# A change to a kernel

A Trainium2 kernel in Tile. Each change is traced through the code before it is run; then its result is given, and at the end why.

## The inputs

From the reference program:

~~~python
kernel_name = 'mk_adaln_attn_ffn_d1_seqx_r4_3b4c06'
~~~

The reference program's inputs, by name, type and shape:

~~~text
x: float32 [32, 64, 1024]
itok_B_0_2: int32 [32]
itok_B_0_7: int32 [32]
L0_cond_W: float32 [1024, 1024]
L0_cond_lora_A: float32 [5, 1024, 32]
L0_cond_lora_B_w: float32 [1024, 32]
L0_attn_w_qkv: float32 [1536, 1024]
L0_attn_b_qkv: float32 [1536]
L0_attn_w_o: float32 [1024, 1024]
L0_attn_b_o: float32 [1024]
L0_cond2_W: float32 [1024, 1024]
L0_cond2_Wr: float32 [8, 1024]
L0_cond2_A: float32 [8, 16, 1024]
L0_cond2_B: float32 [8, 1024, 16]
L0_ffn_W_base: float32 [1024, 1024]
L0_ffn_b_base: float32 [1024]
L0_ffn_W_router: float32 [8, 1024]
L0_ffn_A: float32 [8, 16, 1024]
L0_ffn_B: float32 [8, 1024, 16]
~~~

## The kernel

This version passes the check below.

~~~python
import math
from contextlib import ExitStack
import numpy as np
import concourse.bacc as bacc
import concourse.bass as bass
import concourse.tile as tile
from concourse import mybir
from concourse._compat import with_exitstack
from concourse.bass_utils import run_bass_kernel_spmd
F32 = mybir.dt.float32
I32 = mybir.dt.int32
AF = mybir.ActivationFunctionType
ALU = mybir.AluOpType
AX = mybir.AxisListType
P = 128
D = 1024
KC = D // P
B, S = 32, 64
T = B * S
HD, NH, NKV = 32, 32, 8
E, R = 8, 16
NL, LR = 5, 32
TH = T // 2
BH = TH // S
NT = TH // P
NS = TH // 512
BS = 512 // S
WG = 256
NQ = D + 2 * NKV * HD
NF = D + E * R + E
SCALE = 1.0 / math.sqrt(HD)
_C = {}
_n = 0
for _name, _w in (
    ("ident", P),
    ("cos", S),
    ("sin", S),
    ("mask", S),
    ("parts", 2 * E),
    ("stack", P),
    ("em8", E),
    ("label", 1),
):
    _C[_name] = slice(_n, _n + _w)
    _n += _w
NCONST = _n
def constants():
    c = np.zeros((P, NCONST), np.float32)
    p = np.arange(P)
    c[:, _C["ident"]] = np.eye(P)
    inv = np.float32(1.0) / np.float32(10000.0) ** (np.arange(0, HD, 2, dtype=np.float32) / np.float32(HD))
    ang = np.arange(S, dtype=np.float32)[None, :] * inv.astype(np.float32)[(p % HD) // 2][:, None]
    c[:, _C["cos"]] = np.cos(ang)
    c[:, _C["sin"]] = np.sin(ang) * np.where(p % 2 == 0, -1.0, 1.0)[:, None]
    c[:, _C["mask"]] = np.where(np.arange(S)[None, :] <= (p % S)[:, None], 0.0, -1e20)
    c[:, _C["parts"]] = (p % 32)[:, None] == np.arange(2 * E)[None, :]
    c[:, _C["stack"]] = (p % LR)[:, None] == (p % LR)[None, :]
    c[:, _C["em8"]] = np.arange(E) - E
    c[:, _C["label"]] = (p // LR)[:, None]
    return c
@with_exitstack
def block_kernel(ctx: ExitStack, tc: tile.TileContext, a, out: bass.AP):
    nc = tc.nc
    PSUM = bass.MemoryType.PSUM
    const = ctx.enter_context(tc.tile_pool(name="const", bufs=1))
    xp = ctx.enter_context(tc.tile_pool(name="xp", bufs=1))
    wp = ctx.enter_context(tc.tile_pool(name="wp", bufs=2))
    scratch = ctx.enter_context(tc.tile_pool(name="scratch", bufs=1, space=bass.MemoryType.DRAM))
    tp = ctx.enter_context(tc.tile_pool(name="tp", bufs=11))
    sm = ctx.enter_context(tc.tile_pool(name="sm", bufs=4))
    psum = ctx.enter_context(tc.tile_pool(name="psum", bufs=5, space=PSUM))
    def ps_tile(name):
        return psum.tile([P, 512], F32, tag="ps", name=name)
    def group_bank(name):
        return psum.tile([P, 512], F32, tag="bank", name=name, bufs=3)
    def tmp(name):
        return tp.tile([P, 512], F32, tag="t", name=name)
    def small(name):
        return sm.tile([P, NT, E], F32, tag="small", name=name, bufs=12)
    def resident(name, shape):
        t = const.tile(shape, F32, tag=name, name=name)
        nc.sync.dma_start(t, a[name])
        return t
    cst = const.tile([P, NCONST], F32, tag="consts", name="consts")
    ident, parts = cst[:, _C["ident"]], cst[:, _C["parts"]]
    stack = cst[:, _C["stack"]]
    cos, sin = cst[:, _C["cos"]], cst[:, _C["sin"]]
    mask = cst[:, _C["mask"]]
    em8, labelc = cst[:, _C["em8"]], cst[:, _C["label"]]
    lab_i = const.tile([P, B], I32, tag="lab_i", name="lab_i")
    nc.gpsimd.dma_start(lab_i, a["labels"].partition_broadcast(P))
    lang_i = const.tile([P, B // 2], I32, tag="lang_i", name="lang_i")
    for j in range(2):
        nc.gpsimd.dma_start(lang_i[j * S : (j + 1) * S, :], a["langs"][j].partition_broadcast(S))
    def load_x(hf, then=None):
        t = [xp.tile([P, TH], F32, tag=f"x{kc}", name=f"x{kc}_{hf}") for kc in range(KC)]
        for kc in range(KC):
            nc.sync.dma_start(t[kc], a["xT"][kc, :, hf * TH : (hf + 1) * TH])
            if then is not None:
                then(kc)
        return t
    in_order = ctx.enter_context(ExitStack())
    in_order.enter_context(tc.manual_schedule(engines={mybir.EngineType.SP}))
    a1_first = wp.tile([P, KC, NL * LR], F32, tag="w", name="a1_0")
    nc.sync.dma_start(a1_first[:, :2], a["a1"][:, :2])
    x_first = load_x(0, lambda kc: kc == 0 and nc.sync.dma_start(a1_first[:, 2:], a["a1"][:, 2:]))
    nc.sync.dma_start(cst, a["consts"])
    biases = resident("biases", [P, 10 + 2 * KC])
    bqk, bo, bb = biases[:, 0:10], biases[:, 10 : 10 + KC], biases[:, 10 + KC :]
    bv = const.tile([P, NKV * HD], F32, tag="bv", name="bv")
    nc.gpsimd.dma_start(bv, a["bv"].partition_broadcast(P))
    lab = const.tile([P, B], F32, tag="lab", name="lab")
    nc.vector.tensor_copy(lab, lab_i)
    wrap = const.tile([P, B], F32, tag="wrap", name="wrap")
    nc.vector.tensor_scalar(wrap, lab, 0.0, float(NL), ALU.is_lt, ALU.mult)
    nc.vector.tensor_add(lab, lab, wrap)
    nc.vector.tensor_scalar(lab, lab, 0.0, float(NL - 1), ALU.max, ALU.min)
    pick = const.tile([P, B], F32, tag="pick", name="pick")
    nc.vector.tensor_scalar(pick, lab, labelc, 0.5, ALU.is_equal, ALU.mult)
    pick4 = const.tile([P, B], F32, tag="pick4", name="pick4")
    nc.vector.tensor_scalar(pick4, lab, float(NL - 1), 0.5, ALU.is_equal, ALU.mult)
    lang = const.tile([P, B // 2], F32, tag="lang", name="lang")
    nc.vector.tensor_copy(lang, lang_i)
    nc.vector.tensor_scalar(lang, lang, float(E), None, ALU.subtract)
    lbias = const.tile([P, B // 2, E], F32, tag="lbias", name="lbias")
    nc.vector.tensor_tensor(
        lbias,
        em8.unsqueeze(1).to_broadcast([P, B // 2, E]),
        lang.unsqueeze(2).to_broadcast([P, B // 2, E]),
        ALU.is_equal,
    )
    nc.vector.tensor_scalar(lbias, lbias, 5.0, None, ALU.mult)
    H = KC // 2
    def by_sequence(m):
        return m.rearrange("p (b t) -> p b t", t=S)
    def weight_sums(w, name, s=None):
        h = w.shape[1] // 2
        a11, a12 = w[:, :h, :P], w[:, h:, :P]
        a21, a22 = w[:, :h, P:], w[:, h:, P:]
        if s is None:
            s = wp.tile([P, 4, h, P], F32, tag="s", name=f"s_{name}")
        nc.gpsimd.tensor_add(s[:, 0], a21, a22)
        nc.gpsimd.tensor_sub(s[:, 1], s[:, 0], a11)
        nc.gpsimd.tensor_sub(s[:, 2], a11, a21)
        nc.gpsimd.tensor_sub(s[:, 3], a12, s[:, 1])
        return s
    def column_sums(t, b, cols):
        b11, b12, b21, b22 = b(0, 0), b(0, 1), b(1, 0), b(1, 1)
        t1, t2, t3, t4 = (cols(x) for x in t)
        nc.vector.tensor_sub(t1, b12, b11)
        nc.vector.tensor_sub(t2, b22, t1)
        nc.vector.tensor_sub(t3, b22, b12)
        nc.vector.tensor_sub(t4, b21, t2)
    class Columns:
        def __init__(self, b, n, h, tiles):
            self.b, self.n, self.h, self.tiles = b, n, h, tiles
        def make(self, kc):
            whole = len(self.b(kc, 0).shape) == 2
            column_sums(
                [t[kc] for t in self.tiles],
                lambda i, c: self.b(i * self.h + kc, c),
                lambda t: t[:, : self.n] if whole else by_sequence(t),
            )
        def __call__(self, j, kc):
            return self.tiles[j][kc][:, : self.n]
    def columns(name, pool, b, n, h=H):
        tiles = [pool.tile([P, h, 512], F32, tag=f"sum{j}", name=f"sum{j}_{name}") for j in range(4)]
        return Columns(b, n, h, [[t[:, kc, :] for kc in range(h)] for t in tiles])
    def all_column_sums(name, pool, b, n):
        t = columns(name, pool, b, n)
        for kc in range(H):
            t.make(kc)
        return t
    class Group:
        def __init__(self, name, w, s, t, out, extra=None, known=None, bank=group_bank, late=False):
            self.name, self.out, self.extra, self.known, self.late = name, out, extra, known, late
            self.n, self.b, self.new = t.n, t.b, bank
            h = self.h = w.shape[1] // 2
            self.weights = {"11": w[:, :h, :P], "12": w[:, h:, :P], "22": w[:, h:, P:]}
            for j in range(4):
                self.weights[f"s{j + 1}"] = s[:, j]
            self.t = t
        def right(self, x, kc):
            if x[0] == "t":
                return self.t(int(x[1]) - 1, kc)
            return self.b((int(x[0]) - 1) * self.h + kc, int(x[1]) - 1)
        def bank(self, x):
            return self.new(f"{self.name}_{x}")[:, : self.n]
        def sum(self, x):
            return tmp(f"{self.name}_{x}")[:, : self.n]
        tail = None
        def mult(self, ps, left, right, first=False):
            for kc in range(self.h):
                nc.tensor.matmul(
                    ps,
                    self.weights[left][:, kc, :],
                    self.right(right, kc),
                    start=first and kc == 0,
                    stop=kc == self.h - 1,
                    skip_group_check=True,
                )
            if self.tail is not None:
                lhs, rhs = self.tail(left, right)
                nc.tensor.matmul(ps, lhs, rhs, start=False, stop=True, skip_group_check=True)
        def more(self, ps, r, c):
            if self.extra is not None:
                for lhs, rhs in self.extra(r, c):
                    nc.tensor.matmul(ps, lhs, rhs, start=False, stop=True, skip_group_check=True)
        def tell(self, r, c, add):
            if self.known is not None:
                self.known(r, c, add)
        def p1(self):
            self.x, self.add10 = self.bank("x"), self.sum("p1")
            self.mult(self.x, "11", "11", True)
            nc.scalar.copy(self.add10, self.x)
            self.tell(1, 0, self.add10)
        def p6(self):
            self.y, self.add01 = self.bank("y"), self.sum("u1")
            self.mult(self.y, "s2", "t2", True)
            nc.vector.tensor_add(self.add01, self.y, self.add10)
            self.tell(0, 1, self.add01)
        def p5(self):
            self.z = self.bank("z")
            self.mult(self.z, "s1", "t1", True)
            if not self.late:
                self.more(self.z, 1, 1)
        def p7(self):
            self.mult(self.y, "s3", "t3")
            self.add11 = self.sum("u2")
            nc.vector.tensor_add(self.add11, self.y, self.add10)
            self.tell(1, 1, self.add11)
        def out11(self):
            self.out(1, 1, self.z, self.add11)
        def p2(self):
            self.mult(self.x, "12", "21")
            if not self.late:
                self.out00()
        def out00(self):
            self.more(self.x, 0, 0)
            self.out(0, 0, self.x, None)
        def p3(self):
            self.mult(self.z, "s4", "22")
            self.more(self.z, 0, 1)
            self.out(0, 1, self.z, self.add01)
        def p4(self):
            self.mult(self.y, "22", "t4")
            if not self.late:
                self.out10()
        def out10(self):
            self.more(self.y, 1, 0)
            self.out(1, 0, self.y, self.add10)
        def main(self):
            for step in (self.p1, self.p6, self.p5, self.p7, self.out11, self.p2, self.p3, self.p4):
                step()
        def early(self):
            for step in (self.p1, self.p2, self.p6, self.p5, self.p7, self.out11, self.p4, self.p3):
                step()
        def without_extra(self):
            for step in (self.p1, self.p6, self.p5, self.p7, self.p2, self.p4):
                step()
        def with_extra(self):
            self.more(self.z, 1, 1)
            self.out11()
            self.out00()
            self.p3()
            self.out10()
    class RankGroup(Group):
        def __init__(self, name, w, s, t, out, rank):
            super().__init__(name, w, s, t, out, late=True)
            self.rank = rank
        def rows(self, ps, r, c, at):
            lhs, rhs = self.rank(r, c, slice(at * LR, (at + 1) * LR))
            nc.tensor.matmul(ps, lhs, rhs, start=False, stop=True, skip_group_check=True)
        def together(self):
            for at, (ps, r, c) in enumerate(((self.x, 0, 0), (self.y, 1, 0), (self.z, 1, 1))):
                self.rows(ps, r, c, at)
            self.out11()
            self.out(0, 0, self.x, None)
        def p4(self):
            self.mult(self.y, "22", "t4")
            self.out(1, 0, self.y, self.add10)
        def p3(self):
            self.mult(self.z, "s4", "22")
            self.rows(self.z, 0, 1, 3)
            self.out(0, 1, self.z, self.add01)
        def main(self):
            for step in (self.p1, self.p6, self.p5, self.p7, self.p2, self.together, self.p4, self.p3):
                step()
    def load_w(from_, name):
        w = wp.tile([P, KC, WG], F32, tag="w", name=f"w_{name}")
        nc.sync.dma_start(w, from_)
        return w
    hp = ctx.enter_context(tc.tile_pool(name="hp", bufs=2))
    def ranks(hf, x, a1=None):
        if a1 is None:
            a1 = wp.tile([P, KC, NL * LR], F32, tag="w", name=f"a1_{hf}")
            nc.sync.dma_start(a1, a["a1"])
        low = hp.tile([P, TH], F32, tag="hw", name=f"low_{hf}")
        halves = [slice(s * 512, (s + 1) * 512) for s in range(NS)]
        hps = [ps_tile(f"h1_{hf}_{s}") for s in range(NS)]
        hps4 = [ps_tile(f"h14_{hf}_{s}") for s in range(NS)]
        for k4 in range(0, KC, 4):
            for kc in range(k4, k4 + 4):
                for s, cols in enumerate(halves):
                    nc.tensor.matmul(
                        hps[s], a1[:, kc, :P], x[kc][:, cols], start=(kc == 0), stop=(kc == KC - 1)
                    )
            for s, cols in enumerate(halves):
                for j in range(4):
                    nc.tensor.matmul(
                        hps4[s][j * LR : (j + 1) * LR],
                        a1[:, k4 + j, P:],
                        x[k4 + j][:, cols],
                        start=(k4 == 0),
                        stop=(k4 > 0),
                    )
        for s, cols in enumerate(halves):
            more = tmp(f"low4_{hf}_{s}")
            for d, ps, pk in ((low[:, cols], hps[s], pick), (more, hps4[s], pick4)):
                b0 = hf * BH + s * BS
                nc.vector.tensor_tensor(
                    by_sequence(d),
                    by_sequence(ps),
                    pk[:, b0 : b0 + BS].unsqueeze(2).to_broadcast([P, BS, S]),
                    ALU.mult,
                )
            nc.vector.tensor_add(more, low[:, cols], more)
            ps = ps_tile(f"low_{hf}_{s}")
            nc.tensor.matmul(ps, stack, more, start=True, stop=True)
            nc.scalar.copy(low[:, cols], ps)
        return low
    low_first = ranks(0, x_first, a1_first)
    cqkv = scratch.tile([P, KC, NQ], F32, tag="cqkv", name="cqkv")
    cffn = scratch.tile([P, KC, NF], F32, tag="cffn", name="cffn")
    b1q = const.tile([P, NQ], F32, tag="b1q", name="b1q")
    b1d = const.tile([P, 5, P], F32, tag="b1d", name="b1d")
    b2s = scratch.tile([P, NF], F32, tag="b2s", name="b2s")
    wos = scratch.tile([P, 8, 4, 2, P], F32, tag="wos", name="wos")
    def differences(dst, src, n):
        v = src[:, : n * 2 * P].rearrange("p (g r o) -> p g r o", r=2, o=P)
        nc.gpsimd.tensor_sub(dst, v[:, :, 0, :], v[:, :, 1, :])
    with tc.tile_pool(name="gen", bufs=1) as gen:
        def low_rows(name, low, right, n, dst):
            for at in range(0, n, 512):
                m = min(512, n - at)
                ps = ps_tile(f"{name}_{at}")
                for kc in range(KC):
                    nc.tensor.matmul(
                        ps[:, :m], low[:, kc, :], right[:, kc, at : at + m],
                        start=kc == 0, stop=kc == KC - 1,
                    )
                rows = tmp(f"{name}o_{at}")
                nc.scalar.copy(rows[:, :m], ps[:, :m])
                nc.scalar.dma_start(dst[:, at : at + m], rows[:, :m])
        def rank_rows(name, low, right, n, dst):
            for at in range(0, n, 512):
                ps = ps_tile(f"{name}_{at}")
                for n, kc in enumerate((0, 4, 1, 5, 2, 6, 3, 7)):
                    g = n % 4 * LR
                    nc.tensor.matmul(
                        ps[g : g + LR], low[:, kc, :], right[:, kc, at : at + 512],
                        start=n < 4, stop=n >= 4,
                    )
                rows = tmp(f"{name}o_{at}")
                nc.scalar.copy(rows, ps)
                ps = ps_tile(f"{name}s_{at}")
                nc.tensor.matmul(ps, stack, rows, start=True, stop=True)
                nc.scalar.copy(dst[:, at : at + 512], ps)
        def multiply(name, inner, right, n, dst, at, diagonal=False, more=None, first=None):
            h = n // 2
            def b(kc, c):
                return right[:, kc, c * h : (c + 1) * h]
            t = all_column_sums(name, gen, b, h)
            for g in range(4):
                w = first if g == 0 and first is not None else load_w(a[inner][g], f"{name}{g}")
                def out(r, c, ps, add, g=g):
                    o = tmp(f"{name}{g}{r}{c}")[:, :h]
                    if add is None:
                        nc.scalar.copy(o, ps)
                    else:
                        nc.vector.tensor_add(o, ps, add)
                    if diagonal and r == c:
                        d = o[:, g * P : (g + 1) * P]
                        nc.vector.tensor_add(d, d, ident)
                    nc.scalar.dma_start(dst[:, g + r * H, at + c * h : at + (c + 1) * h], o)
                group = Group(f"{name}{g}", w, weight_sums(w, f"{name}{g}"), t, out)
                if g == 0:
                    group.early()
                else:
                    group.main()
                if more is not None:
                    more(g, w)
        wq = gen.tile([P, KC, D], F32, tag="right", name="wq")
        wkv = gen.tile([P, KC, NQ - D], F32, tag="wkv", name="wkv")
        w3 = gen.tile([P, KC, D], F32, tag="right", name="w3")
        w3x = gen.tile([P, KC, NF - D], F32, tag="w3x", name="w3x")
        w = load_w(a["w1"][0], "cq0")
        b1 = gen.tile([P, KC, LR], F32, tag="b1", name="b1")
        nc.sync.dma_start(b1, a["b1"])
        for kc in (0, 4, 1, 5, 2, 6, 3, 7):
            nc.sync.dma_start(wq[:, kc, :], a["wqkv"][:, kc, :D])
        rank_rows("b1q", b1, wq, D, b1q)
        def load_kv(g, w):
            if g == 1:
                nc.sync.dma_start(wkv, a["wqkv"][:, :, D:])
        multiply("cq", "w1", wq, D, cqkv, 0, more=load_kv, first=w)
        rank_rows("b1kv", b1, wkv, NQ - D, b1q[:, D:])
        differences(b1d, b1q, 5)
        def load_w3(g, w):
            if g == 1:
                nc.sync.dma_start(w3, a["w3"][:, :, :D])
                nc.sync.dma_start(w3x, a["w3"][:, :, D:])
        multiply("ckv", "w1", wkv, NQ - D, cqkv, D, more=load_w3)
        b2 = gen.tile([P, KC, P], F32, tag="w_os", name="b2")
        nc.sync.dma_start(b2, a["b2"])
        low_rows("b2f", b2, w3, D, b2s)
        low_rows("b2x", b2, w3x, NF - D, b2s[:, D:])
        def narrow(g, w):
            for r in range(2):
                ps = ps_tile(f"cx{g}{r}")
                for kc in range(KC):
                    nc.tensor.matmul(
                        ps[:, : NF - D], w[:, kc, r * P : (r + 1) * P], w3x[:, kc, :],
                        start=kc == 0, stop=kc == KC - 1,
                    )
                o = tmp(f"cx{g}{r}")[:, : NF - D]
                nc.scalar.copy(o, ps[:, : NF - D])
                nc.scalar.dma_start(cffn[:, g + r * H, D:], o)
            for n in range(2 * g, 2 * g + 2):
                wo = gen.tile([P, H, WG], F32, tag="w_os", name=f"w_os{n}")
                nc.sync.dma_start(wo, a["wo"][n % 4, :, n // 4 * H : (n // 4 + 1) * H, :])
                s = gen.tile([P, 4, 2, P], F32, tag="s_os", name=f"s_os{n}")
                weight_sums(wo, None, s)
                nc.gpsimd.dma_start(wos[:, n], s)
        multiply("cf", "w2", w3, D, cffn, 0, diagonal=True, more=narrow)
    in_order.close()
    late = {}
    def load_late():
        late["logits"] = const.tile([P, KC, 32], F32, tag="wr", name="wr")
        nc.gpsimd.memset(late["logits"], 0.0)
        nc.sync.dma_start(late["logits"][:, :, :E], a["wr2"])
        nc.sync.dma_start(late["logits"][:, :, E : 2 * E], cffn[:, :, NF - E :])
    def gates_of(n, hf, lgv, more):
        nm = f"r{n}_{hf}"
        def wide(v):
            return v.unsqueeze(2).to_broadcast([P, NT, E])
        def one(name):
            return sm.tile([P, NT], F32, tag="one", name=f"{name}{nm}", bufs=10)
        em = em8.unsqueeze(1).to_broadcast([P, NT, E])
        l1 = small(f"l1{nm}")
        nc.vector.tensor_add(l1, lgv, more)
        def first_max(lv, k):
            m = one(f"m{k}")
            nc.vector.tensor_reduce(m, lv, AX.X, ALU.max)
            eq = small(f"eq{k}{nm}")
            nc.vector.tensor_tensor(eq, lv, wide(m), ALU.is_equal)
            nc.vector.tensor_mul(eq, eq, em)
            i = one(f"i{k}")
            nc.vector.tensor_reduce(i, eq, AX.X, ALU.min)
            oh = small(f"oh{k}{nm}")
            nc.vector.tensor_tensor(oh, em, wide(i), ALU.is_equal)
            return m, oh
        m1, oh1 = first_max(l1, 1)
        l2 = small(f"l2{nm}")
        nc.vector.scalar_tensor_tensor(l2, oh1, -3e38, l1, ALU.mult, ALU.add)
        m2, oh2 = first_max(l2, 2)
        e = one("e")
        nc.vector.tensor_sub(e, m2, m1)
        nc.scalar.activation(e, e, AF.Exp)
        g1 = one("g1")
        nc.vector.tensor_scalar(g1, e, 0.5, 0.5, ALU.mult, ALU.add)
        nc.vector.reciprocal(g1, g1)
        g2 = one("g2")
        nc.vector.tensor_mul(g2, g1, e)
        nc.vector.tensor_mul(oh1, oh1, wide(g1))
        nc.vector.tensor_mul(oh2, oh2, wide(g2))
        nc.vector.tensor_add(oh1, oh1, oh2)
        gates = late["pool"].tile([P, NT, E, R], F32, tag="gates", name=f"gates{nm}")
        nc.gpsimd.tensor_copy(gates, oh1.unsqueeze(3).to_broadcast([P, NT, E, R]))
        return gates
    def scaled(n, hf, h, gates):
        nm = f"r{n}_{hf}"
        both = hp.tile([P, TH], F32, tag="hw", name=f"hw{nm}")
        hw = [both[:, s * 512 : (s + 1) * 512] for s in range(NS)]
        for s in range(NS):
            gp = ps_tile(f"gp{nm}_{s}")
            for i in range(4):
                nc.tensor.transpose(
                    gp[:, i * P : (i + 1) * P],
                    gates[:, s * 4 + i, :, :].rearrange("p e r -> p (e r)"),
                    ident,
                )
            gs = tmp(f"gs{nm}_{s}")
            nc.scalar.copy(gs, gp)
            nc.vector.tensor_mul(hw[s], h[s], gs)
        return hw
    def scoped(name, bufs=1, side="left"):
        return pools.enter_context(tc.tile_pool(name=name, bufs=bufs, side=side, reuse_waits="tile"))
    for hf in range(2):
        x = x_first if hf == 0 else load_x(hf)
        def x_half(kc, c, x=x):
            return x[kc].rearrange("p (b c t) -> p b c t", c=2, t=S)[:, :, c, :]
        pools = ExitStack()
        act = scoped(f"act{hf}")
        ep = scoped(f"e{hf}", 8)
        attention, pools = pools, ExitStack()
        xt = all_column_sums(f"x{hf}", scoped(f"sums_x{hf}"), x_half, 512)
        low = low_first if hf == 0 else ranks(hf, x)
        def low_half(c, low=low):
            return low.rearrange("p (b c t) -> p b c t", c=2, t=S)[:, :, c, :]
        q = act.tile([P, 2, BH, 4, S], F32, tag="q", name=f"q_{hf}")
        k = act.tile([P, 2, BH, S], F32, tag="k", name=f"k_{hf}")
        v = act.tile([P, NT, NKV * HD], F32, tag="v", name=f"v_{hf}")
        def rope(oc, s, raw):
            bs = slice(s, BH, 2)
            dst = q[:, oc // 4, bs, oc % 4, :] if oc < KC else k[:, oc - KC, bs, :]
            c3 = cos.unsqueeze(1).to_broadcast([P, BS, S])
            s3 = sin.unsqueeze(1).to_broadcast([P, BS, S])
            t2 = tmp(f"t2_{hf}_{oc}_{s}")
            rv, t2v = by_sequence(raw), by_sequence(t2)
            nc.vector.stream_shuffle(t2, raw, [i ^ 1 for i in range(32)])
            nc.gpsimd.tensor_mul(rv, rv, c3)
            nc.vector.tensor_mul(t2v, t2v, s3)
            nc.vector.tensor_add(dst, rv, t2v)
        def qk_pair(g):
            w = load_w(cqkv[:, :, g * WG : (g + 1) * WG], f"qk{hf}{g}")
            def out(r, c, ps, add):
                oc = 2 * g + r
                raw = tmp(f"raw_{hf}_{oc}_{c}")
                bias = bqk[:, oc : oc + 1]
                if add is None:
                    nc.scalar.activation(raw, ps, AF.Identity, bias=bias)
                else:
                    nc.vector.scalar_tensor_tensor(raw, ps, bias, add, ALU.add, ALU.add)
                rope(oc, c, raw)
            def rank(r, c, rows):
                b = b1d[rows, g, :] if (r, c) == (0, 1) else b1q[rows, (2 * g + r) * P : (2 * g + r + 1) * P]
                return b, low_half(c)[rows]
            return RankGroup(f"qk{hf}{g}", w, weight_sums(w, f"qk{hf}{g}"), xt, out, rank)
        def v_tile(t):
            ps = ps_tile(f"v_{hf}_{t}")
            for kc in range(KC):
                nc.tensor.matmul(
                    ps[:, :WG], x[kc][:, t * P : (t + 1) * P], wv[:, kc, :], start=(kc == 0), stop=False
                )
            nc.tensor.matmul(
                ps[:, :WG], low[:LR, t * P : (t + 1) * P], b1q[:LR, 5 * WG :], start=False, stop=True
            )
            nc.vector.tensor_add(v[:, t, :], ps[:, :WG], bv)
        def scores(u):
            g, b0 = u // 4, u % 4 * 4
            sc = [ps_tile(f"sc_{hf}_{u}_{j}") for j in range(4)]
            for n in range(8):
                mp, b = n // 4, b0 + n % 4
                for j in range(4):
                    rows = slice(j * HD, (j + 1) * HD)
                    nc.tensor.matmul(
                        sc[j][:, n * S : (n + 1) * S],
                        q[rows, g, b, 2 * mp : 2 * mp + 2, :].rearrange("p m t -> p (m t)"),
                        k[rows, g, b, :],
                        start=True,
                        stop=True,
                    )
            return sc
        units = {}
        def per_key(v):
            return v.rearrange("p (n t) -> p n t", t=S)
        def wide(v):
            return v.unsqueeze(2).to_broadcast([P, 8, S])
        def masked(u):
            units[u] = []
            for j, sc in enumerate(scores(u)):
                e = ep.tile([P, 512], F32, tag="e", name=f"e_{hf}_{u}_{j}")
                nc.vector.tensor_add(
                    per_key(e), per_key(sc), mask.unsqueeze(1).to_broadcast([P, 8, S])
                )
                units[u].append(e)
        def maxima(u, js=range(4)):
            for j in js:
                ev = per_key(units[u][j])
                top = sm.tile([P, 8], F32, tag="top", name=f"top_{hf}_{u}_{j}", bufs=6)
                nc.vector.tensor_reduce(top, ev, AX.X, ALU.max)
                nc.gpsimd.tensor_sub(ev, ev, wide(top))
        def normalised(u):
            for e in units[u]:
                nc.scalar.activation(e, e, AF.Exp, scale=SCALE)
            for two in range(2):
                tot = sm.tile([P, 2, 8], F32, tag="tot", name=f"tot_{hf}_{u}_{two}", bufs=4)
                es = [per_key(e) for e in units[u][2 * two : 2 * two + 2]]
                for i in range(2):
                    nc.vector.tensor_reduce(tot[:, i], es[i], AX.X, ALU.add)
                nc.vector.reciprocal(tot, tot)
                for i in range(2):
                    nc.gpsimd.tensor_mul(es[i], es[i], wide(tot[:, i]))
        def turned(u):
            turned = []
            for j, e in enumerate(units.pop(u)):
                pt = ps_tile(f"pt_{hf}_{u}_{j}")
                for n in range(4):
                    nc.tensor.transpose(pt[:, n * P : (n + 1) * P], e[:, n * P : (n + 1) * P], ident)
                ws = wsp.tile([P, 512], F32, tag="ws", name=f"ws_{hf}_{u}_{j}")
                nc.scalar.copy(ws, pt)
                turned.append(ws)
            return turned
        def values(u, turned):
            g, b0 = u // 4, u % 4 * 4
            av = [ps_tile(f"av_{hf}_{u}_{b}") for b in range(2)]
            for i in range(2):
                for j in range(4):
                    for b in range(2):
                        rows, head = slice(b * S, (b + 1) * S), 4 * g + j
                        nc.tensor.matmul(
                            av[b][j * HD : (j + 1) * HD, i * 256 : (i + 1) * 256],
                            v[rows, b0 // 2 + i, head * HD : (head + 1) * HD],
                            turned[j][rows].rearrange("p (m i q) -> p i m q", m=2, i=2)[:, i],
                            start=True,
                            stop=True,
                        )
            for b in range(2):
                nc.scalar.copy(
                    q[:, g, b0 + b : b0 + 4 : 2, :, :],
                    av[b].rearrange("p (i m t) -> p i m t", i=2, t=S),
                )
        for g in (4, 0, 1, 2):
            qk_pair(g).main()
        if hf == 0:
            load_late()
        def o_columns(G):
            return lambda kc, c: q[:, G, c::2, kc, :]
        def o_load(G, p):
            nm = f"o{hf}{G}{p}"
            w = wp.tile([P, 2, H, WG], F32, tag="w", name=f"w_{nm}")
            s = wp.tile([P, 2, 4, 2, P], F32, tag="s", name=f"s_{nm}")
            for i in range(2):
                nc.sync.dma_start(w[:, i], a["wo"][2 * p + i, :, G * H : (G + 1) * H, :])
                nc.sync.dma_start(s[:, i], wos[:, 4 * G + 2 * p + i])
            return w, s
        def o_sums(G, tiles, u0, u1):
            b0, b1 = 2 * (u0 % 4), 2 * (u1 - 1) % 8 + 2
            def b(i, c, kcs):
                return q[:, G, 2 * b0 + c : 2 * b1 : 2, 2 * i + kcs.start : 2 * i + kcs.stop, :]
            for kcs in [slice(0, 2)] if not isinstance(tiles[0], list) else [slice(0, 1), slice(1, 2)]:
                def cols(t):
                    if isinstance(t, list):
                        return by_sequence(t[kcs.start]).unsqueeze(2)[:, b0:b1]
                    return t.rearrange("p k (b t) -> p b k t", t=S)[:, b0:b1]
                column_sums(tiles, lambda i, c: b(i, c, kcs), cols)
        def o_pairs(G, p, ws, t, banks):
            nm = f"o{hf}{G}{p}"
            w, s = ws
            def group(i):
                g = 2 * p + i
                def known(r, c, add):
                    xo = x_half(g + r * H, c)
                    nc.gpsimd.tensor_add(xo, xo, by_sequence(add))
                def out_o(r, c, ps, add):
                    xo = x_half(g + r * H, c)
                    if G == 0:
                        bias = bo[:, g + r * H : g + r * H + 1]
                        nc.vector.scalar_tensor_tensor(xo, by_sequence(ps), bias, xo, ALU.add, ALU.add)
                    else:
                        nc.vector.tensor_add(xo, by_sequence(ps), xo)
                return Group(f"{nm}{i}", w[:, i], s[:, i], t, out_o, None, known, banks[i])
            return [group(i) for i in range(2)]
        with tc.manual_schedule():
            g = qk_pair(3)
            wv = load_w(cqkv[:, :, 5 * WG :], f"v{hf}")
            g.p1()
            masked(0)
            g.p6()
            maxima(0)
            g.p5()
            g.p7()
            g.p2()
            g.together()
            g.p4()
            normalised(0)
            g.p3()
            pools.close()
            wsp = scoped(f"ws{hf}", 4)
            sums = scoped(f"sums_o{hf}")
            t0 = [sums.tile([P, 2, 512], F32, tag=f"sum{j}", name=f"sum{j}_o{hf}0") for j in range(4)]
            masked(1)
            v_tile(0)
            maxima(1)
            for u, first, second in ((0, 1, 2), (1, 3, 4), (2, 5, 6), (3, 7, None)):
                ws = turned(u)
                v_tile(first)
                normalised(u + 1)
                masked(u + 2)
                if second is not None:
                    v_tile(second)
                maxima(u + 2)
                values(u, ws)
                o_sums(0, t0, u, u + 1)
                if u == 0:
                    wo0 = o_load(0, 0)
            wo1 = o_load(0, 1)
            ot = Columns(o_columns(0), 512, 2, [[t[:, kc, :] for kc in range(2)] for t in t0])
            pairs = o_pairs(0, 0, wo0, ot, (group_bank, group_bank))
            pairs += o_pairs(0, 1, wo1, ot, (group_bank, group_bank))
            for u in range(4, 8):
                o = pairs[u - 4]
                ws = turned(u)
                o.p1()
                if u < 7:
                    normalised(u + 1)
                if u < 6:
                    masked(u + 2)
                o.p6()
                o.p5()
                o.p2()
                o.p7()
                if u < 6:
                    maxima(u + 2, range(2))
                if u == 6:
                    wo0 = o_load(1, 0)
                if u == 7:
                    t1 = [
                        [ep.tile([P, 512], F32, tag="e", name=f"sumo{hf}{j}{kc}") for kc in range(2)]
                        for j in range(4)
                    ]
                    o_sums(1, t1, 4, 7)
                values(u, ws)
                o.out11()
                o.p4()
                if u < 6:
                    maxima(u + 2, range(2, 4))
                o.p3()
            o_sums(1, t1, 7, 8)
            ot = Columns(o_columns(1), 512, 2, t1)
            wo1 = o_load(1, 1)
            pairs = o_pairs(1, 0, wo0, ot, (group_bank, ps_tile))
            pools.close()
            xt = columns(f"y{hf}", scoped(f"sums_y{hf}", side="right"), x_half, 512)
            for p in range(2):
                for step in ("p1", "p6", "p5", "p7", "p2", "p4", "out11", "p3"):
                    for o in pairs:
                        getattr(o, step)()
                    if p == 1 and step in ("p5", "p2"):
                        xt.make(("p5", "p2").index(step))
                pairs = o_pairs(1, 1, wo1, ot, (group_bank, ps_tile))
            attention.close()
        late["pool"] = fp = scoped(f"ffn{hf}", side="right")
        b2f = fp.tile([P, NF], F32, tag="b2f", name=f"b2f_{hf}")
        nc.sync.dma_start(b2f, b2s)
        b3 = fp.tile([P, D], F32, tag="b3", name=f"b3_{hf}")
        nc.sync.dma_start(b3, a["b3"])
        bd = fp.tile([P, 2, P], F32, tag="bd", name=f"bd_{hf}")
        bs = fp.tile([P, 4, 3, P], F32, tag="bs", name=f"bs_{hf}")
        th = fp.tile([P, 4, 512], F32, tag="th", name=f"th_{hf}")
        for kc in range(2, H):
            xt.make(kc)
        lg = ps_tile(f"lg_{hf}")
        for c in range(2):
            rows = ps_tile(f"lgrows_{hf}_{c}")
            for kc in range(KC):
                at = kc % 4 * 32
                nc.tensor.matmul(
                    rows[at : at + 32],
                    late["logits"][:, kc, :],
                    x_half(kc, c),
                    start=(kc < 4),
                    stop=(kc >= 4),
                )
            rs = tmp(f"lgs_{hf}_{c}")
            nc.scalar.copy(rs, rows)
            for i in range(4):
                t = 4 * c + i
                nc.tensor.matmul(
                    lg[:, t * 2 * E : (t + 1) * 2 * E],
                    rs[:, i * P : (i + 1) * P],
                    parts,
                    start=True,
                    stop=True,
                )
        lgv = lg[:, : NT * 2 * E].rearrange("p (t n e) -> p t n e", n=2, e=E)
        lg3 = small(f"lg3_{hf}")
        nc.vector.tensor_copy(lg3, lgv[:, :, 1, :])
        gates2 = gates_of("2", hf, lgv[:, :, 0, :], lbias[:, hf * NT : (hf + 1) * NT, :])
        w = wp.tile([P, KC, WG], F32, tag="w", name=f"w_h{hf}")
        nc.sync.dma_start(w[:, :, :P], a["a2"])
        nc.sync.dma_start(w[:, :, P:], cffn[:, :, D : D + P])
        h = {}
        def out_h(r, c, ps, add):
            h[r, c] = tmp(f"h{hf}{r}{c}")
            if add is None:
                nc.scalar.copy(h[r, c], ps)
            else:
                nc.vector.tensor_add(h[r, c], ps, add)
        Group(f"h{hf}", w, weight_sums(w, f"h{hf}"), xt, out_h).early()
        b2v, b3v = (b[:, :D].rearrange("p (g r o) -> p g r o", r=2, o=P) for b in (b2f, b3))
        for i, b in enumerate((b2v, b3v)):
            nc.gpsimd.tensor_sub(bd[:, i], b[:, 0, 0], b[:, 0, 1])
        nc.gpsimd.tensor_add(bs[:, 0], b2v[:, 1:, 1], b3v[:, 1:, 1])
        nc.gpsimd.tensor_sub(bs[:, 1], bs[:, 0], b2v[:, 1:, 0])
        nc.gpsimd.tensor_sub(bs[:, 2], b2v[:, 1:, 0], b2v[:, 1:, 1])
        nc.gpsimd.tensor_sub(bs[:, 3], b3v[:, 1:, 0], bs[:, 1])
        def ffn_pair(g):
            w = load_w(cffn[:, :, g * WG : (g + 1) * WG], f"f{hf}{g}")
            def out_f(r, c, ps, add):
                oc = 2 * g + r
                o = tmp(f"o_{hf}_{oc}_{c}")
                if add is None:
                    nc.scalar.activation(o, ps, AF.Identity, bias=bb[:, oc : oc + 1])
                else:
                    nc.vector.scalar_tensor_tensor(o, ps, bb[:, oc : oc + 1], add, ALU.add, ALU.add)
                nc.scalar.dma_start(out[oc, :, hf, c, :], o)
            def extra(r, c):
                if (r, c) == (0, 1):
                    return [(bd[:, 0], hw2[1]), (bd[:, 1], hw3[1])]
                return [(b2v[:, 0, r], hw2[c]), (b3v[:, 0, r], hw3[c])]
            def tail(left, right):
                lhs = {"11": b2v[:, g, 0], "12": b3v[:, g, 0], "22": b3v[:, g, 1]}
                rhs = {"11": hw2[0], "21": hw3[0], "22": hw3[1]}
                return (
                    bs[:, int(left[1]) - 1, g - 1] if left[0] == "s" else lhs[left],
                    th[:, int(right[1]) - 1] if right[0] == "t" else rhs[right],
                )
            s = weight_sums(w, f"f{hf}{g}")
            if g == 0:
                return Group(f"f{hf}{g}", w, s, xt, out_f, extra, late=True)
            group = Group(f"f{hf}{g}", w, s, xt, out_f)
            group.tail = tail
            return group
        hw2 = scaled("2", hf, [h[0, c] for c in range(2)], gates2)
        ps = ps_tile(f"lgx_{hf}")
        for t in range(NT):
            nc.tensor.matmul(
                ps[:, t * E : (t + 1) * E],
                hw2[t // 4][:, t % 4 * P : (t % 4 + 1) * P],
                b2f[:, NF - E :],
                start=True,
                stop=True,
            )
        gates3 = gates_of("3", hf, ps[:, : NT * E].rearrange("p (t e) -> p t e", e=E), lg3)
        for c in range(2):
            ps = ps_tile(f"hx_{hf}_{c}")
            nc.tensor.matmul(ps, b2f[:, D : D + P], hw2[c], start=True, stop=True)
            nc.vector.tensor_add(h[1, c], h[1, c], ps)
        first = ffn_pair(0)
        first.without_extra()
        hw3 = scaled("3", hf, [h[1, c] for c in range(2)], gates3)
        first.with_extra()
        column_sums([th[:, j] for j in range(4)], lambda i, c: (hw2, hw3)[i][c], lambda t: t)
        for g in range(1, 4):
            ffn_pair(g).main()
        pools.close()
def _paired(w):
    return w.reshape(KC, P, 2, 4, P).transpose(3, 1, 0, 2, 4).reshape(4, P, KC, 2 * P)
def _chunked(w):
    return w.reshape(KC, P, -1).transpose(1, 0, 2)
def _by_member(w):
    s = w.shape[1:]
    return w.reshape(2, 4, 4, HD, *s).swapaxes(1, 2).reshape(-1, *s)
def kernel(
    x,
    itok_B_0_2,
    itok_B_0_7,
    L0_cond_W,
    L0_cond_lora_A,
    L0_cond_lora_B_w,
    L0_attn_w_qkv,
    L0_attn_b_qkv,
    L0_attn_w_o,
    L0_attn_b_o,
    L0_cond2_W,
    L0_cond2_Wr,
    L0_cond2_A,
    L0_cond2_B,
    L0_ffn_W_base,
    L0_ffn_b_base,
    L0_ffn_W_router,
    L0_ffn_A,
    L0_ffn_B,
):
    n = np.asarray
    wqkv, bqkv = n(L0_attn_w_qkv), n(L0_attn_b_qkv)
    rows = [_by_member(wqkv[:D]), wqkv[D:]]
    bias = np.concatenate([_by_member(bqkv[:D]), bqkv[D : D + 256], n(L0_attn_b_o), n(L0_ffn_b_base)])
    arrays = {
        "consts": constants(),
        "labels": n(itok_B_0_2),
        "langs": n(itok_B_0_7).reshape(2, 4, 2, 2).transpose(2, 0, 3, 1).reshape(2, B // 2),
        "xT": n(x).reshape(T, D).T.reshape(KC, P, T),
        "w1": _paired(n(L0_cond_W)),
        "a1": _chunked(n(L0_cond_lora_A).transpose(1, 0, 2).reshape(D, NL * LR)),
        "b1": _chunked(n(L0_cond_lora_B_w)),
        "wqkv": _chunked(np.concatenate(rows).T),
        "bv": bqkv[D + 256 :],
        "biases": bias.reshape(-1, P).T,
        "wo": _paired(_by_member(n(L0_attn_w_o).T)),
        "w2": _paired(n(L0_cond2_W)),
        "wr2": _chunked(n(L0_cond2_Wr).T),
        "a2": _chunked(n(L0_cond2_A).reshape(E * R, D).T),
        "b2": _chunked(n(L0_cond2_B).transpose(1, 0, 2).reshape(D, E * R)),
        "w3": _chunked(
            np.concatenate(
                [n(L0_ffn_W_base), n(L0_ffn_A).reshape(E * R, D), n(L0_ffn_W_router)]
            ).T
        ),
        "b3": n(L0_ffn_B).transpose(0, 2, 1).reshape(E * R, D),
    }
    arrays = {f"in_{name}": np.ascontiguousarray(v) for name, v in arrays.items()}
    nc = bacc.Bacc("TRN2", target_bir_lowering=False, num_devices=1)
    aps = {
        name[3:]: nc.dram_tensor(name, v.shape, mybir.dt.from_np(v.dtype), kind="ExternalInput").ap()
        for name, v in arrays.items()
    }
    out = nc.dram_tensor("outT", (KC, P, 2, 2, 512), F32, kind="ExternalOutput").ap()
    with tile.TileContext(nc) as tc:
        block_kernel(tc, aps, out)
    r = run_bass_kernel_spmd(nc, [arrays], core_ids=[0])
    o = n(r.results[0]["outT"]).reshape(D, 2, 2, BS, S)
    return np.ascontiguousarray(o.transpose(1, 3, 2, 4, 0)).reshape(B, S, D)
~~~

## The check

Each version is built for the chip and then run in the instruction-level simulator with its race detector on. The run must end, and the outputs must be finite and agree with the reference within bounds. A version can fail by a data race, a semaphore race, a deadlock, NaN or inf, wrong values, a read of memory that it has not written, or a refusal by the build. The simulator fills memory that was never written with NaN and refuses most reads of bytes that still belong to an earlier tile. Tile gives a tile its slot at its first write; tiles of one tag take their slots in the order in which the code first writes them, while other ready work may be reordered; a deadlock over slots is found when the kernel is built. The race detector takes semaphore waits and drains, with what follows from them, as order. Queue order serves between TensorE's matmuls and transposes, except in the row-tile case below; on another engine it does not order a compute instruction's write after an earlier compute instruction's read, whatever the distance. It also counts as data races, when nothing orders them, two engines on one PSUM bank and 32-partition quadrant, reads included; two matmuls from different row tiles of one tiling mode into one bank and quadrant; and two Pool instructions in which different Q7 cores both read or both write the same 16 partitions, the cores being counted from each operand's start partition. A wait on an engine's compute instruction covers its earlier compute instructions. Most reads of SBUF or PSUM bytes last written under another tensor's name are refused, padding included.

## Change 1, to the kernel above

~~~diff
--- before.py
+++ after.py
@@ -103,7 +103,7 @@
     in_order.enter_context(tc.manual_schedule(engines={mybir.EngineType.SP}))
     a1_first = wp.tile([P, KC, NL * LR], F32, tag="w", name="a1_0")
     nc.sync.dma_start(a1_first[:, :2], a["a1"][:, :2])
-    x_first = load_x(0, lambda kc: kc == 0 and nc.sync.dma_start(a1_first[:, 2:], a["a1"][:, 2:]))
+    x_first = load_x(0, lambda kc: kc == 1 and nc.sync.dma_start(a1_first[:, 2:], a["a1"][:, 2:]))
     nc.sync.dma_start(cst, a["consts"])
     biases = resident("biases", [P, 10 + 2 * KC])
     bqk, bo, bb = biases[:, 0:10], biases[:, 10 : 10 + KC], biases[:, 10 + KC :]
@@ -521,7 +521,12 @@
             nc.vector.stream_shuffle(t2, raw, [i ^ 1 for i in range(32)])
             nc.gpsimd.tensor_mul(rv, rv, c3)
             nc.vector.tensor_mul(t2v, t2v, s3)
-            nc.vector.tensor_add(dst, rv, t2v)
+            rotated()
+            unfinished.append((dst, rv, t2v))
+        unfinished = []
+        def rotated():
+            while unfinished:
+                nc.vector.tensor_add(*unfinished.pop())
         def qk_pair(g):
             w = load_w(cqkv[:, :, g * WG : (g + 1) * WG], f"qk{hf}{g}")
             def out(r, c, ps, add):
@@ -537,16 +542,31 @@
                 b = b1d[rows, g, :] if (r, c) == (0, 1) else b1q[rows, (2 * g + r) * P : (2 * g + r + 1) * P]
                 return b, low_half(c)[rows]
             return RankGroup(f"qk{hf}{g}", w, weight_sums(w, f"qk{hf}{g}"), xt, out, rank)
-        def v_tile(t):
-            ps = ps_tile(f"v_{hf}_{t}")
+        begun = {}
+        def v_ranks(*ts):
+            for at, t in enumerate(ts):
+                begun[t] = group_bank(f"v_{hf}_{t}")[:, :WG]
+                rows = slice(at * LR, (at + 1) * LR)
+                nc.tensor.matmul(
+                    begun[t],
+                    low[rows, t * P : (t + 1) * P],
+                    b1q[rows, 5 * WG :],
+                    start=True,
+                    stop=False,
+                    skip_group_check=True,
+                )
+        def v_mult(t):
             for kc in range(KC):
                 nc.tensor.matmul(
-                    ps[:, :WG], x[kc][:, t * P : (t + 1) * P], wv[:, kc, :], start=(kc == 0), stop=False
+                    begun[t],
+                    x[kc][:, t * P : (t + 1) * P],
+                    wv[:, kc, :],
+                    start=False,
+                    stop=kc == KC - 1,
+                    skip_group_check=True,
                 )
-            nc.tensor.matmul(
-                ps[:, :WG], low[:LR, t * P : (t + 1) * P], b1q[:LR, 5 * WG :], start=False, stop=True
-            )
-            nc.vector.tensor_add(v[:, t, :], ps[:, :WG], bv)
+        def v_out(t):
+            nc.vector.tensor_add(v[:, t, :], begun.pop(t), bv)
         def scores(u):
             g, b0 = u // 4, u % 4 * 4
             sc = [ps_tile(f"sc_{hf}_{u}_{j}") for j in range(4)]
@@ -567,9 +587,9 @@
             return v.rearrange("p (n t) -> p n t", t=S)
         def wide(v):
             return v.unsqueeze(2).to_broadcast([P, 8, S])
-        def masked(u):
+        def masked(u, sc=None):
             units[u] = []
-            for j, sc in enumerate(scores(u)):
+            for j, sc in enumerate(sc or scores(u)):
                 e = ep.tile([P, 512], F32, tag="e", name=f"e_{hf}_{u}_{j}")
                 nc.vector.tensor_add(
                     per_key(e), per_key(sc), mask.unsqueeze(1).to_broadcast([P, 8, S])
@@ -621,7 +641,7 @@
                     q[:, g, b0 + b : b0 + 4 : 2, :, :],
                     av[b].rearrange("p (i m t) -> p i m t", i=2, t=S),
                 )
-        for g in (4, 0, 1, 2):
+        for g in (4, 0, 1):
             qk_pair(g).main()
         if hf == 0:
             load_late()
@@ -663,36 +683,50 @@
                 return Group(f"{nm}{i}", w[:, i], s[:, i], t, out_o, None, known, banks[i])
             return [group(i) for i in range(2)]
         with tc.manual_schedule():
-            g = qk_pair(3)
-            wv = load_w(cqkv[:, :, 5 * WG :], f"v{hf}")
-            g.p1()
-            masked(0)
-            g.p6()
-            maxima(0)
-            g.p5()
-            g.p7()
-            g.p2()
-            g.together()
-            g.p4()
-            normalised(0)
-            g.p3()
+            rotated()
+            pair = qk_pair(2)
+            for u in range(2):
+                g = pair
+                g.p1()
+                masked(u)
+                g.p6()
+                maxima(u)
+                g.p5()
+                g.p7()
+                g.p2()
+                if u == 0:
+                    pair = qk_pair(3)
+                else:
+                    wv = load_w(cqkv[:, :, 5 * WG :], f"v{hf}")
+                g.together()
+                normalised(u)
+                g.p4()
+                g.p3()
+            v_ranks(0, 1)
+            v_mult(0)
+            rotated()
             pools.close()
             wsp = scoped(f"ws{hf}", 4)
             sums = scoped(f"sums_o{hf}")
             t0 = [sums.tile([P, 2, 512], F32, tag=f"sum{j}", name=f"sum{j}_o{hf}0") for j in range(4)]
-            masked(1)
-            v_tile(0)
-            maxima(1)
-            for u, first, second in ((0, 1, 2), (1, 3, 4), (2, 5, 6), (3, 7, None)):
+            v_out(0)
+            for u in range(4):
+                first, second = 2 * u + 1, 2 * u + 2
                 ws = turned(u)
-                v_tile(first)
-                normalised(u + 1)
+                if u > 0:
+                    normalised(u + 1)
+                v_mult(first)
+                v_out(first)
+                if u > 0:
+                    o_sums(0, t0, u - 1, u)
                 masked(u + 2)
-                if second is not None:
-                    v_tile(second)
+                if u < 3:
+                    v_ranks(second, second + 1)
+                    v_mult(second)
                 maxima(u + 2)
+                if u < 3:
+                    v_out(second)
                 values(u, ws)
-                o_sums(0, t0, u, u + 1)
                 if u == 0:
                     wo0 = o_load(0, 0)
             wo1 = o_load(0, 1)
@@ -703,11 +737,20 @@
                 o = pairs[u - 4]
                 ws = turned(u)
                 o.p1()
+                if u == 4:
+                    o_sums(0, t0, 3, 4)
                 if u < 7:
                     normalised(u + 1)
+                else:
+                    t1 = [
+                        [ep.tile([P, 512], F32, tag="e", name=f"sumo{hf}{j}{kc}") for kc in range(2)]
+                        for j in range(4)
+                    ]
+                    o_sums(1, t1, 4, 7)
+                sc = scores(u + 2) if u < 6 else None
+                o.p6()
                 if u < 6:
-                    masked(u + 2)
-                o.p6()
+                    masked(u + 2, sc)
                 o.p5()
                 o.p2()
                 o.p7()
@@ -715,12 +758,6 @@
                     maxima(u + 2, range(2))
                 if u == 6:
                     wo0 = o_load(1, 0)
-                if u == 7:
-                    t1 = [
-                        [ep.tile([P, 512], F32, tag="e", name=f"sumo{hf}{j}{kc}") for kc in range(2)]
-                        for j in range(4)
-                    ]
-                    o_sums(1, t1, 4, 7)
                 values(u, ws)
                 o.out11()
                 o.p4()
@@ -734,11 +771,11 @@
             pools.close()
             xt = columns(f"y{hf}", scoped(f"sums_y{hf}", side="right"), x_half, 512)
             for p in range(2):
-                for step in ("p1", "p6", "p5", "p7", "p2", "p4", "out11", "p3"):
+                for step in ("p1", "p6", "p5", "p7", "p2", "out11", "p4", "p3"):
                     for o in pairs:
                         getattr(o, step)()
-                    if p == 1 and step in ("p5", "p2"):
-                        xt.make(("p5", "p2").index(step))
+                    if p == 1 and step in ("p5", "out11"):
+                        xt.make(("p5", "out11").index(step))
                 pairs = o_pairs(1, 1, wo1, ot, (group_bank, ps_tile))
             attention.close()
         late["pool"] = fp = scoped(f"ffn{hf}", side="right")
~~~

### Trace

1. Hunks in order.
 - `load_x(0, lambda kc: kc == 1 ...)`: the second part of `a1_first` is queued on SP after the second x chunk.
 - `rope`: the add into `dst` goes to a list `unfinished` and is emitted by `rotated()`. Touches tag "t" (11 slots) and q, k.
 - `v_tile` becomes `v_ranks`, `v_mult`, `v_out`: tag "bank" (3 slots) instead of "ps", rank matmul first, rows 0:32 or 32:64.
 - `masked(u, sc=None)` may take ready scores.
 - The plain loop runs pairs 4, 0, 1; pairs 2 and 3 move into the manual section, with units 0 and 1.
 - Unit loops: `o_sums` later by one unit, `normalised(1)` earlier, v tiles reshuffled.
 - u = 4..7: `o_sums(0, t0, 3, 4)` after `o.p1()`, `scores` before p6, `t1` earlier.
 - Final pairs: out11 before p4, `xt.make` after "p5" and "out11".

2. `a1_first`. Does any reader come before the second DMA? The only reader is `ranks(0, x_first, a1_first)`, after `load_x` returns. At kc=1 `then` issues the DMA of `[:, 2:]`, so all 8 chunks are written by then. Each DMA writes a disjoint part under one name.

3. Deferred add, order of values. `rope` emits shuffle, Pool multiply, Vector multiply, then `rotated()` (the previous entry), then appends its own. So one entry at most is pending.
 First trip, pair 4: out(1,1) leaves oc 9, s=1; out(0,0) emits that and leaves oc 8, s=0; then oc 9, s=0; then oc 8, s=1 stays pending until pair 0's first output.
 After pair 1, oc 2, s=1 is pending, and the manual section begins with `rotated()`, ahead of `masked(0)`.
 Unit 0 reads q group 0 (oc 0 to 3, pairs 0 and 1) and `k[rows, 0, ...]` (oc 8). All are emitted. Unit 1 has group 0 too. Unit 4 is the first to read q group 1 (pairs 2 and 3); it is masked at u=2 of the loop, while `rotated()` after `v_mult(0)` flushes pair 3's last entry. No q or k element is read unwritten.

4. Deferred add, slots. Could the held raw and t2 exhaust tag "t"? In one pair: p1, u1, u2 are 3; pending raw and t2 are 2; the next raw and t2 are 2. That is 7 of 11. Across pairs, the pending 2 sit beside the new p1, u1, u2 and then raw, t2: again 7. Since the add comes after only those two first writes, no tile waits for a slot behind it.

5. `v_ranks`, values. `begun[t]` is a [128, 256] slice of a bank. The rank matmul has `start=True`, then eight matmuls with `start=False`. By the Trainium skill's PSUM page the first clears the bits of its bank and quadrants and sets those of its columns, so the eight accumulate.
 For `at`=1 the rows are 32:64 of `low` and `b1q`. Do these hold the same numbers as rows 0:32? `low` comes from `nc.tensor.matmul(ps, stack, more...)` and b1q from `nc.tensor.matmul(ps, stack, rows...)`; `stack` is 1 where p%32 agrees, so every 32-row block holds the same sum. Both operands start at 32, legal for a row tile.

6. `v_ranks`, row tiles. Is a rank matmul in row tile 32 followed by a 128-row matmul into one bank a race? The counted case is two row tiles of one tiling mode. A 32-row and a 128-row matmul are of two modes, so queue order serves. `begun[0]` and `begun[1]` lie in different banks. The earlier use of a slot, for example z with `rows(self.z, 0, 1, 3)`, is followed by a Vector read and the release, which PE waits on before the new write. No two row tiles of one mode meet unordered.

7. Bank slots. Before `v_ranks(0, 1)`, pair 3's x is read by out(0,0), y by p4, z by p3, all emitted. Trip u=0: `begun` 0 is read by `v_out(0)`; tile 1 by `v_out(1)`; then 2 and 3 take slots. u=1: 3 out, then 4 and 5. u=2: 5 out, then 6 and 7. u=3: 7 out and `if u < 3` stops. At most 2 of 3 are live, none at u=4's `o.p1()`. NT is 8, so tiles 0 to 7 are each made once.
 `values(u)` reads v tiles 2u and 2u+1 for u=0..3: 2u was out in the previous trip (0 before the loop), 2u+1 in this one, ahead of `values`.

8. Tags "w" and "s", two slots each. Pair 2's w is loaded with pair 1's still held; pair 3's load needs pair 1's slot, whose matmuls are all earlier in PE order. `wv` at u=1 needs pair 2's slot, whose p3 was in trip 0. `o_load(0, 0)` needs pair 3's slot, done; `o_load(0, 1)` needs wv's slot, last read by `v_mult(7)` at u=3, earlier. Pool's `weight_sums` for pair 3 waits only for its DMA. No cycle appears.
 `pools.close()` frees `sums_x` after pair 3's p4, the last reader of `xt`.

9. Tag "e", 8 slots. `masked(0)` and `masked(1)` take 8. u=0: `turned(0)` pops 4 and their transposes are ahead of `masked(2)`'s scores. `normalised(1)` ran earlier, and `if u > 0` skips it at u=0; u=1 does 2, u=3 does 4, u=6 does 7. Each unit is masked, maximised and normalised once. At u=7 `t1` takes 8 after `turned(7)` has popped the last unit, and no units remain.

10. Tag "ps", 5 slots. For u=4: four pt tiles, copied by ScalarE ahead of its later work; scores(6) take four; then p6 on "bank"; then the mask adds. Does Vector wait on something PE holds behind? Vector's p6 add waits for p6's matmuls, queued after the scores, which need only ScalarE's copies of pt. The masks then free the slots before `values` takes two. It runs through.
 In `masked`, `sc or scores(u)` is evaluated once before the loop rebinds `sc`; the list is non-empty.

11. `o_sums`. u=1 does unit 0, u=3 unit 2, u=4 unit 3 with b0=6, b1=8. Each follows its `values`. Does `o.p1()` at u=4 read t0 before unit 3's sums? p1 uses "11","11", which goes through `self.b`, that is q, complete after `values(3)`. p6 is the first to use "t2", after `o_sums(0, t0, 3, 4)`. At u=7, `o_sums(1, t1, 4, 7)` covers b 0 to 6, units 4 to 6, all with values done; unit 7 follows the loop.

12. Final pairs. out11 needs z from p5 and u2 from p7, both earlier; p3 writes z after out11. p4 only touches y and add10. `make(0)` reads x 0 and 4, `make(1)` x 1 and 5, finished in p=0 (g = 0, 1), while p=1 changes 2, 3, 6, 7. Both indices are made once, and `range(2, H)` does the rest.

13. Weighing. No step left a fault. The riskiest new access is the rank matmul at rows 32:64 opening a bank that eight 128-row matmuls then add to; it is closed by `start=True` on it and the `stack` replication of `low` and `b1q`. Next is the deferred add, closed by `rotated()` ahead of `masked(0)` and again ahead of unit 4. What remains is the builder's own scheduling, not visible here. The forecast is a pass.

Verdict before the run: it passes the check (chance of passing: 88 in 100).

### Result

The version passed the check.

## Why change 1 passed

A near version read memory that it had not written, or went out of bounds:

~~~text
RuntimeError: Attempt to read data for sbuf tensor q_0_1215 (id: 191) accessed memory that's potentially conflicting with
  - w3_188 (line 395, id: 33)
~~~

From that version to this one:

~~~diff
--- before.py
+++ after.py
@@ -684,4 +684,5 @@
             return [group(i) for i in range(2)]
         with tc.manual_schedule():
+            rotated()
             pair = qk_pair(2)
             for u in range(2):
~~~

Deferring the `dst` add could most easily have broken at the start of the manual section. `rope` now ends with `rotated()` and then `unfinished.append((dst, rv, t2v))`, so each pair's last add waits for a later call. Pair 1's last output is `self.out(0, 1, self.z, self.add01)`, hence oc 2, s = 1. It stays pending when the loop `for g in (4, 0, 1)` ends.

Next, `masked(0)` reads q group 0 right after pair 2's `g.p1()`. In `scores(0)`, `mp` = 1 reads members `2 * mp : 2 * mp + 2`, that is 2 and 3, for b = 0 to 3. At b = 1 and 3 member 2 is exactly the pending data. Pair 2's first output, which would flush it, comes only in `g.together()`.

The added `rotated()` before `pair = qk_pair(2)` emits the add first. The near version lacks only that line, and its run refuses a read of `q_0_1215` over bytes that still carry `w3_188`, a tile of the closed `gen` pool. The message does not name the reader; it is likely a `scores(0)` matmul.

The rule comes from the stated check: most reads of bytes still belonging to an earlier tile are refused. Tile orders a read only after writes already traced. The second `rotated()`, after `v_mult(0)`, likewise covers oc 6, s = 1 before `masked(4)`; its removal is not run.

On a chip. No chip run of this version is shown, and a pass in the simulator leaves that open.

The trace in hindsight. The forecast was right. Step 3 decided it: it named the pending oc 2, s = 1 and the `rotated()` ahead of `masked(0)`, the very line the near version lacks.

Step 1: "pairs 2 and 3 move into the manual section" is false of pair 3; `g = qk_pair(3)` already stood there, and only pair 2 moves.

Step 4: "only those two first writes" is false at a pair boundary. p1, u1, u2, raw and t2 are five; the live count of 7 of 11 stands.

Step 7: "Trip u=0: `begun` 0 is read by `v_out(0)`" is false; that call stands before the loop, as the step later says.

Step 8: "waits only for its DMA" is false. Pair 3's tag "s" tile also needs pair 1's slot, whose matmul readers are queued earlier.

Step 12: "p4 only touches y and add10" is false; its `out10` updates `xo`, and `out_o` does not read the `add10` it is given.

The pass settles the slot and row-tile doubts for the check only.

To carry over. When a write is moved onto a deferred list flushed by a later call, find the last entry left pending at each phase change and check that a flush is emitted before the first read of those elements.
